# A change to a kernel

A Trainium2 kernel in raw Bass. Each change is traced through the code before it is run; then its result is given, and at the end why.

## The inputs

From the reference program:

~~~python
kernel_name = 'mk_gnn_preln_d2_gnn_r32_db7d26'
~~~

The reference program's inputs, by name, type and shape:

~~~text
x: float32 [96, 1024]
src: int32 [1632]
dst: int32 [1632]
edge_type_5: int32 [1632]
edge_type_8: int32 [1632]
L0_gnn_edge_type_weights: float32 [4]
L0_gnn_wq: float32 [1024, 1024]
L0_gnn_bq: float32 [1024]
L0_gnn_wk: float32 [1024, 1024]
L0_gnn_bk: float32 [1024]
L0_gnn_wv: float32 [1024, 1024]
L0_gnn_bv: float32 [1024]
L0_gnn_wiq: float32 [1024, 1024]
L0_gnn_biq: float32 [1024]
L0_gnn_wik: float32 [1024, 1024]
L0_gnn_bik: float32 [1024]
L0_gnn_wiv: float32 [1024, 1024]
L0_gnn_biv: float32 [1024]
L0_gnn_wo: float32 [1024, 1024]
L0_gnn_bo: float32 [1024]
L1_gnn_weight: float32 [8, 1024, 1024]
L1_gnn_root: float32 [1024, 1024]
L1_gnn_bias: float32 [1024]
L1_gnn_w_gate: float32 [2048, 1024]
L1_gnn_b_gate: float32 [1024]
~~~

## The kernel

This version passes the check below.

~~~python
from contextlib import ExitStack
import numpy as np
import concourse.bass as bass
from concourse import mybir
F32 = mybir.dt.float32
F32R = mybir.dt.float32r
F16 = mybir.dt.float16
I32 = mybir.dt.int32
ALU = mybir.AluOpType
ACT = mybir.ActivationFunctionType
AX = mybir.AxisListType
P = 128
LN_EPS = 1e-5
NO_EDGE = -1e30
WQ, WK, WIQ, WIK, WV, WIV, WO, ROOT, REL0 = range(9)
RELATIONS = 8
WG_X, WG_U = REL0 + RELATIONS, REL0 + RELATIONS + 1
PIECES = 4
SEQUENCE = [WQ, WK, WIQ, WIK, WV, WIV, WO, ROOT, WG_X, *range(REL0, REL0 + RELATIONS), WG_U]
KINDS = [0, 2, 1, 3]
SLOTS = 12
def pieces_ahead(n):
    m = SEQUENCE[n // 4]
    return {WQ: 4, WK: 4, WIQ: 5, WIK: 5, WV: 6, WIV: 7, WO: 8, ROOT: 10}.get(m, SLOTS)
B_Q, B_K, B_IQ, B_IK, B_V, B_IV, B_O, B_U, B_Z = range(9)
TAKEN = [WQ, WK, WIQ, WIK, WV, WIV, WO, REL0 + RELATIONS - 1]
def gnn_kernel(nc, x, weights, biases, edge_columns, edge_rows, type_weights, out):
    N, D = x.shape
    C = D // P
    HALF = D // 2
    CH = C // 2
    R = RELATIONS
    HEADS = 16
    HD = D // HEADS
    HH = HEADS // 2
    HQ = HH // 2
    EP = edge_columns.shape[0]
    EC = edge_columns.shape[1] // 4
    E = EP * EC
    BANK_CHUNKS = EC // 4
    SCALE = float(HD) ** -0.5
    N_PIECES = PIECES * len(SEQUENCE)
    TW = N * CH
    NB = biases.shape[0]
    assert D == 1024 and N % 32 == 0 and N <= P and EC == 16 and EP <= P
    assert weights.shape[0] == N_PIECES
    with ExitStack() as ctx:
        def sb(name, shape, dt=F32):
            return ctx.enter_context(nc.sbuf_tensor(name, shape, dt))
        def sem(name):
            return ctx.enter_context(nc.semaphore(name))
        raw = sb("raw", [P, SLOTS, CH * HALF])
        x_sb = sb("x_sb", [N, D])
        rows = sb("rows", [N, D])
        v2 = sb("v2", [P, D])
        out_rows = sb("out_rows", [N, D])
        hT = sb("hT", [P, C * N])
        qT = sb("qT", [P, C * N])
        kT = sb("kT", [P, C * N])
        q2T = sb("q2T", [P, C * N])
        k2T = sb("k2T", [P, C * N])
        xT = sb("xT", [P, C * N])
        uT = sb("uT", [P, C * N])
        gateT = sb("gateT", [P, C * N])
        baseT = sb("baseT", [P, C * N])
        outT = sb("outT", [P, C * N])
        mean = sb("mean", [P, C, R * N])
        centredT, squareT, h2T = qT, q2T, kT
        chunk_sum = k2T[:, 0:4 * N].rearrange("p (t n) -> p t n", n=N)
        x1_diag, x1_scale = k2T[0:N, 4 * N:5 * N], k2T[:, 5 * N:6 * N]
        inv_width = sb("inv_width", [P, HD])
        rT = uT
        scale_diag, scale_all = k2T[0:N, 0:N], k2T[:, N:2 * N]
        attn = sb("attn", [N, HEADS * N])
        attnT = sb("attnT", [N, HEADS * N])
        msgs = [sb(f"msgs_{s}", [N, D], F32R) for s in ("high", "low")]
        counts = sb("counts", [N, R * N], F32R)
        per_count = sb("per_count", [P, R * N])
        bias_rows = sb("bias_rows", [NB * C, P])
        bias_cols = sb("bias_cols", [P, NB * C])
        ident = sb("ident", [P, P])
        ones = sb("ones", [P, P], F32R)
        pow_args = sb("pow_args", [N, 2])
        stats = sb("stats", [N, 2, 6])
        ones_f = sb("ones_f", [N, P])
        moments = sb("moments", [N, 4])
        row_max = sb("row_max", [N, HEADS])
        row_sum = sb("row_sum", [N, HEADS])
        row_inv = sb("row_inv", [N, HEADS])
        edge_i = sb("edge_i", [EP, 4 * EC], I32)
        edge_f = sb("edge_f", [EP, 4 * EC])
        edge_tmp = sb("edge_tmp", [EP, 6 * EC])
        key_mul = sb("key_mul", [2, EP], F16)
        node_iota = sb("node_iota", [EP, R * N], F16)
        src_hot = sb("src_hot", [EP, EC, N], F16)
        dst_hot = sb("dst_hot", [EP, EC, N], F16)
        base_i = sb("base_i", [EP, EC], I32)
        tw_in = sb("tw_in", [N, 4])
        tw = sb("tw", [N, 16])
        mask = sb("mask", [N, N])
        mask_t = sb("mask_t", [N, 4, N])
        code_i = sb("code_i", [N, N], I32)
        code_f = sb("code_f", [N, N])
        code_m = sb("code_m", [N, 2, N])
        row_i = mean[0:2, :, :].rearrange("p c n -> p (c n)").bitcast(I32)[:, 0:E]
        row_h = out_rows[0:2, :].bitcast(F16)[:, 0:E]
        iota_i = per_count[0:EP, :].bitcast(I32)
        same_key = v2[0:EP, :].bitcast(F16)[:, 0:EC * EP].rearrange("p (c e) -> p c e", e=EP)
        rel_hot = mean[0:EP, :, :].rearrange("p c n -> p (c n)").bitcast(F16)[:, 0:EC * R * N]\
            .rearrange("p (e n) -> p e n", n=R * N)
        acc = [ctx.enter_context(nc.psum_tensor(f"acc{i}", [P, 2, HALF], F32)) for i in range(2)]
        turn = ctx.enter_context(nc.psum_tensor("turn", [P, 2, HALF], F32))
        side = ctx.enter_context(nc.psum_tensor("side", [P, 2, HALF], F32))
        x_landed = [sem(f"x_landed{b}") for b in range(2)]
        bias_landed = sem("bias_landed")
        rows_landed = sem("rows_landed")
        edges_landed = sem("edges_landed")
        types_landed = sem("types_landed")
        raw_landed = [sem(f"raw_landed{s}") for s in range(SLOTS)]
        out_landed = sem("out_landed")
        piece_used = sem("piece_used")
        consts_ready = sem("consts_ready")
        vec = sem("vec")
        pool = sem("pool")
        x_turned = sem("x_turned")
        x_biased = sem("x_biased")
        bias_turned = sem("bias_turned")
        bias_ready = sem("bias_ready")
        moments_ready = sem("moments_ready")
        scale_ready = sem("scale_ready")
        diag_ready = sem("diag_ready")
        scale_shown = sem("scale_shown")
        scale_taken = sem("scale_taken")
        h_scaled = sem("h_scaled")
        normed = sem("normed")
        h_turned = sem("h_turned")
        h_ready = sem("h_ready")
        taken = sem("taken")
        edges_ready = sem("edges_ready")
        row_ready = sem("row_ready")
        iota_made = sem("iota_made")
        iota_ready = sem("iota_ready")
        keys_shown = sem("keys_shown")
        keys_compared = sem("keys_compared")
        same_masked = sem("same_masked")
        dup_found = sem("dup_found")
        code_ready = sem("code_ready")
        src_hot_ready = sem("src_hot_ready")
        dst_equal = sem("dst_equal")
        dst_hot_ready = sem("dst_hot_ready")
        rel_hot_ready = sem("rel_hot_ready")
        codes_shown = sem("codes_shown")
        codes_taken = sem("codes_taken")
        code_decoded = sem("code_decoded")
        type_w_ready = sem("type_w_ready")
        soft = sem("soft")
        mask_ready = sem("mask_ready")
        counted = sem("counted")
        counts_taken = sem("counts_taken")
        totals_shown = sem("totals_shown")
        totals_taken = sem("totals_taken")
        per_count_ready = sem("per_count_ready")
        scores_shown = sem("scores_shown")
        scores_taken = sem("scores_taken")
        max_ready = sem("max_ready")
        shifted = sem("shifted")
        exp_ready = sem("exp_ready")
        inv_ready = sem("inv_ready")
        probs_ready = sem("probs_ready")
        attn_turned = sem("attn_turned")
        attn_taken = sem("attn_taken")
        v2_turned = sem("v2_turned")
        v2_ready = sem("v2_ready")
        mixed = sem("mixed")
        mix_ready = sem("mix_ready")
        rows_turned = sem("rows_turned")
        chunks_summed = sem("chunks_summed")
        mean_shown = sem("mean_shown")
        centred = sem("centred")
        r_ready = sem("r_ready")
        squared = sem("squared")
        squares_summed = sem("squares_summed")
        var_shown = sem("var_shown")
        var_ready = sem("var_ready")
        x1_diag_ready = sem("x1_diag_ready")
        x1_scale_shown = sem("x1_scale_shown")
        h2_ready = sem("h2_ready")
        root_taken = sem("root_taken")
        msgs_high = sem("msgs_high")
        msgs_low = sem("msgs_low")
        sums_shown = sem("sums_shown")
        mean_ready = sem("mean_ready")
        tanh_ready = sem("tanh_ready")
        gate_ready = sem("gate_ready")
        z_taken = sem("z_taken")
        z_shown = sem("z_shown")
        out_made = sem("out_made")
        out_turned = sem("out_turned")
        out_ready = sem("out_ready")
        out_first = sem("out_first")
        def edges(k):
            return edge_f[:, k * EC:(k + 1) * EC]
        src_f, dst_f, type5_f, type8_f = (edges(k) for k in range(4))
        tmp = [edge_tmp[:, k * EC:(k + 1) * EC] for k in range(6)]
        key_f, rel_key_f, code_e, base_f, dup_f, zero_f = tmp
        def first_piece(m):
            return PIECES * SEQUENCE.index(m)
        def done_at(m, b):
            return first_piece(m) + 3 + b
        def taken_at(m, b):
            return 2 * TAKEN.index(m) + b + 1
        def bank(t, b):
            return t[:, b, 0:TW]
        def half(t, b):
            return t[:, b * TW:(b + 1) * TW]
        def cols(t, b):
            return t[:, b * HALF:(b + 1) * HALF]
        def fourth(t, q):
            return t[:, q * D // 4:(q + 1) * D // 4]
        def h_turn(q):
            return (turn, acc[1])[q // 2][:, q % 2, 0:2 * N]
        def by_chunk(ap):
            return ap.rearrange("p (c n) -> p c n", n=N)
        def bias_of(m, b):
            at = m * C + b * CH
            return bias_cols[:, at:at + CH].rearrange("p (c a) -> p c a", a=1).to_broadcast([P, CH, N])
        block = ctx.enter_context(nc.Block())
        @block.sync
        def _(sp):
            def fetch(n):
                where = PIECES * SEQUENCE[n // PIECES] + KINDS[n % PIECES]
                ahead = pieces_ahead(n)
                if n >= ahead:
                    sp.wait_ge(piece_used, n - ahead + 1)
                sp.dma_start(raw[:, n % SLOTS, :], weights[where]).then_inc(raw_landed[n % SLOTS], 16)
            sp.dma_start(cols(x_sb, 0), cols(x, 0)).then_inc(x_landed[0], 16)
            for n in range(N_PIECES):
                fetch(n)
            sp.wait_ge(out_ready, 1)
            sp.dma_start(out[:, D - P:D], out_rows[:, D - P:D]).then_inc(out_landed, 16)
            sp.wait_ge(out_landed, 48)
        @block.gpsimd
        def _(gp):
            own = [0]
            def step(ins):
                own[0] += 1
                ins.then_inc(pool, 1)
                gp.wait_ge(pool, own[0])
            step(gp.memset(ident[:, :], 0.0))
            gp.affine_select(out=ident[:, :], in_=ident[:, :], compare_op=ALU.not_equal, fill=1.0, base=0,
                             pattern=[[-1, P]], channel_multiplier=1).then_inc(consts_ready, 1)
            gp.memset(ones[:, :].bitcast(F32), 1.0).then_inc(consts_ready, 1)
            gp.memset(ones_f[:, :], 1.0).then_inc(consts_ready, 1)
            gp.memset(inv_width[:, :], 1.0 / D).then_inc(consts_ready, 1)
            gp.memset(pow_args[:, 0:1], LN_EPS).then_inc(consts_ready, 1)
            gp.memset(pow_args[:, 1:2], -0.5).then_inc(consts_ready, 1)
            gp.iota(iota_i, [[1, R * N]], base=0, channel_multiplier=0).then_inc(iota_made, 1)
            gp.wait_ge(consts_ready, 6)
            def inverse_root():
                gp.tensor_tensor(moments[:, 3:4], moments[:, 2:3], pow_args[:, 1:2],
                                 ALU.pow).then_inc(scale_ready, 1)
            gp.wait_ge(moments_ready, 1)
            step(gp.tensor_tensor(moments[:, 2:3], moments[:, 1:2], pow_args[:, 0:1], ALU.add))
            inverse_root()
            step(gp.memset(key_mul[:, :], 1.0))
            gp.memset(key_mul[0:1, :], float(N)).then_inc(edges_ready, 1)
            gp.wait_ge(edges_landed, 16)
            step(gp.tensor_copy(edge_f[:, :], edge_i[:, :]))
            step(gp.tensor_scalar(zero_f, src_f, float(N), None, ALU.mult))
            gp.tensor_tensor(key_f, zero_f, dst_f, ALU.add).then_inc(edges_ready, 1)
            step(gp.tensor_scalar(dup_f, type8_f, float(N), None, ALU.mult))
            gp.tensor_tensor(rel_key_f, dup_f, dst_f, ALU.add).then_inc(edges_ready, 1)
            step(gp.tensor_scalar(zero_f, type5_f, 0.0, 4.0, ALU.is_equal, ALU.mult))
            step(gp.tensor_tensor(code_e, type5_f, zero_f, ALU.add))
            step(gp.iota(base_i[:, :], [[8, EC]], base=8, channel_multiplier=0))
            step(gp.tensor_copy(base_f, base_i[:, :]))
            step(gp.tensor_tensor(code_e, code_e, base_f, ALU.add))
            gp.wait_ge(keys_compared, 4)
            gp.affine_select(out=same_key[:, :, :], in_=same_key[:, :, :], compare_op=ALU.is_gt, fill=0.0,
                             base=0, pattern=[[0, EC], [1, EP]], channel_multiplier=-1).then_inc(same_masked, 1)
            gp.wait_ge(dup_found, 1)
            step(gp.tensor_scalar(zero_f, dup_f, 0.0, None, ALU.is_equal))
            gp.tensor_tensor(code_e, code_e, zero_f, ALU.mult).then_inc(code_ready, 1)
            gp.wait_ge(code_decoded, 1)
            gp.wait_ge(type_w_ready, 1)
            step(gp.tensor_scalar(code_m[:, 0, :], code_f[:, :], 0.0, 4.0, ALU.is_equal, ALU.mult))
            step(gp.tensor_tensor(code_m[:, 1, :], code_m[:, 0, :], ident[0:N, 0:N], ALU.mult))
            step(gp.tensor_tensor(code_m[:, 0, :], code_f[:, :], code_m[:, 1, :], ALU.add))
            gp.tensor_scalar(mask[:, :], code_m[:, 0, :], 0.0, NO_EDGE, ALU.is_equal, ALU.mult).then_inc(pool, 1)
            for k in range(4):
                gp.tensor_scalar(mask_t[:, k, :], code_m[:, 0, :], float(k + 1), tw[:, 12 + k:13 + k],
                                 ALU.is_equal, ALU.mult).then_inc(pool, 1)
            own[0] += 5
            gp.wait_ge(pool, own[0])
            for k in range(3):
                step(gp.tensor_tensor(mask[:, :], mask[:, :], mask_t[:, k, :], ALU.add))
            gp.tensor_tensor(mask[:, :], mask[:, :], mask_t[:, 3, :], ALU.add).then_inc(mask_ready, 1)
            gp.wait_ge(var_ready, 1)
            inverse_root()
        @block.scalar
        def _(act):
            act.dma_start(cols(x_sb, 1), cols(x, 1)).then_inc(x_landed[1], 16)
            act.dma_start(bias_rows[:, :], biases.rearrange("m (c p) -> (m c) p", p=P)).then_inc(bias_landed, 16)
            act.dma_start(row_i, edge_rows).then_inc(rows_landed, 16)
            act.dma_start(edge_i[:, :], edge_columns).then_inc(edges_landed, 16)
            act.dma_start(tw_in[:, :], type_weights.to_broadcast([N, 4])).then_inc(types_landed, 16)
            act.wait_ge(bias_turned, 1)
            act.activation(bias_cols[:, :], acc[1][:, 1, 0:NB * C], ACT.Copy).then_inc(bias_ready, 1)
            for q in range(4):
                act.wait_ge(h_turned, q + 1)
                act.activation(rT[:, 2 * q * N:2 * (q + 1) * N], h_turn(q), ACT.Copy).then_inc(h_ready, 1)
            act.wait_ge(rows_landed, 16)
            act.activation(row_h, row_i, ACT.Copy).then_inc(row_ready, 1)
            act.wait_ge(iota_made, 1)
            act.activation(node_iota[:, :], iota_i, ACT.Copy).then_inc(iota_ready, 1)
            act.wait_ge(types_landed, 16)
            act.activation(tw[:, 0:4], tw_in[:, :], ACT.Abs).then_inc(soft, 1)
            act.activation(tw[:, 8:12], tw_in[:, :], ACT.Relu).then_inc(soft, 1)
            act.wait_ge(soft, 2)
            act.activation(tw[:, 4:8], tw[:, 0:4], ACT.Exp, scale=-1.0).then_inc(soft, 1)
            act.wait_ge(soft, 3)
            act.activation(tw[:, 0:4], tw[:, 4:8], ACT.Ln, bias=1.0).then_inc(soft, 1)
            def exponentials(h):
                act.wait_ge(shifted, h + 1)
                span = attn[:, h * HH * N:(h + 1) * HH * N]
                act.activation(span, span, ACT.Exp).then_inc(exp_ready, 1)
            def take_attn(h):
                act.wait_ge(attn_turned, h + 1)
                act.activation(attnT[:, h * HH * N:(h + 1) * HH * N].rearrange("p (b m) -> p b m", b=2),
                               (side, turn)[h][0:N, :, 0:HQ * N], ACT.Copy).then_inc(attn_taken, 1)
            def take_v2(b):
                act.wait_ge(v2_turned, b + 1)
                act.activation(cols(v2, b)[0:N, :], turn[0:N, b, :], ACT.Copy).then_inc(v2_ready, 1)
            def take_mix(b):
                act.wait_ge(mixed, b + 1)
                act.activation(half(hT, b), bank(turn, b), ACT.Copy).then_inc(mix_ready, 1)
            exponentials(0)
            exponentials(1)
            take_attn(0)
            take_attn(1)
            take_v2(0)
            take_v2(1)
            take_mix(0)
            take_mix(1)
            for b in range(2):
                act.wait_ge(centred, b + 1)
                act.activation(half(hT, b), half(centredT, b), ACT.Relu).then_inc(r_ready, 1)
            for b in range(2):
                act.activation(half(squareT, b), half(centredT, b), ACT.Square).then_inc(squared, 1)
            act.wait_ge(counted, EC)
            for b in range(2):
                act.activation(half(counts, b), side[0:N, b, 0:TW], ACT.Copy).then_inc(counts_taken, 1)
            act.wait_ge(totals_shown, 1)
            act.activation(per_count[:, :].rearrange("p (b n) -> p b n", b=2), side[:, :, 0:TW],
                           ACT.Copy).then_inc(totals_taken, 1)
            for b in range(2):
                act.wait_ge(rows_turned, b + 1)
                act.activation(cols(msgs[0], b), turn[0:N, b, :], ACT.Copy).then_inc(msgs_high, 1)
            for b in range(2):
                act.wait_ge(taken, taken_at(TAKEN[-1], b))
                act.activation(half(gateT, b), half(uT, b), ACT.Tanh).then_inc(tanh_ready, 1)
            act.wait_ge(out_turned, 1)
            act.activation(cols(out_rows, 0), turn[0:N, 0, :], ACT.Copy).then_inc(out_first, 1)
            act.wait_ge(out_first, 1)
            act.dma_start(cols(out, 0), cols(out_rows, 0)).then_inc(out_landed, 16)
            act.wait_ge(out_turned, 2)
            act.activation(out_rows[:, HALF:D - P], turn[0:N, 1, 0:3 * P], ACT.Copy).then_inc(out_first, 1)
            act.wait_ge(out_first, 2)
            act.dma_start(out[:, HALF:D - P], out_rows[:, HALF:D - P]).then_inc(out_landed, 16)
            act.wait_ge(out_landed, 48)
        @block.vector
        def _(dve):
            own = [0]
            def step(ins):
                own[0] += 1
                ins.then_inc(vec, 1)
                dve.wait_ge(vec, own[0])
            def take(m, b, dst, bias):
                dve.wait_ge(piece_used, done_at(m, b))
                a = acc[1 if SEQUENCE.index(m) % 2 or m >= ROOT else 0]
                dve.tensor_tensor(by_chunk(half(dst, b)), by_chunk(bank(a, b)), bias_of(bias, b),
                                  ALU.add).then_inc(taken, 1)
            def take_both(m, dst, bias):
                for b in range(2):
                    take(m, b, dst, bias)
            def aggregate():
                own[0] += 2
                dve.wait_ge(vec, own[0])
                return dve.bn_aggr(moments[:, 0:2], stats[:, :, :])
            for b in range(2):
                dve.wait_ge(x_landed[b], 16)
                dve.bn_stats(stats[:, b, :], cols(x_sb, b)).then_inc(vec, 1)
            aggregate().then_inc(moments_ready, 1)
            dve.wait_ge(moments_ready, 1)
            for q in range(4):
                dve.tensor_scalar(fourth(rows, q), fourth(x_sb, q), moments[:, 0:1], 0.0,
                                  ALU.subtract, ALU.max).then_inc(normed, 1)
            dve.wait_ge(scale_ready, 1)
            dve.tensor_scalar(scale_diag[:, :], ident[0:N, 0:N], moments[:, 3:4], None,
                              ALU.mult).then_inc(diag_ready, 1)
            dve.wait_ge(bias_ready, 1)
            for b in range(2):
                dve.wait_ge(x_turned, b + 1)
                dve.tensor_tensor(by_chunk(half(xT, b)), by_chunk(bank(side, b)), bias_of(B_O, b),
                                  ALU.add).then_inc(x_biased, 1)
            def compare_keys(r):
                dve.wait_ge(keys_shown, r + 1)
                if r == 0:
                    dve.wait_ge(edges_ready, 2)
                shown = (turn, side)[r]
                for b in range(2):
                    c = (2 * r + b) * BANK_CHUNKS
                    key = key_f[:, c:c + BANK_CHUNKS].rearrange("p (c a) -> p c a", a=1)
                    dve.tensor_tensor(same_key[:, c:c + BANK_CHUNKS, :],
                                      shown[0:EP, b, 0:BANK_CHUNKS * EP].rearrange("p (c e) -> p c e", e=EP),
                                      key.to_broadcast([EP, BANK_CHUNKS, EP]),
                                      ALU.is_equal).then_inc(keys_compared, 1)
            def one_hot(dst, node, done):
                dve.tensor_tensor(dst[:, :, :],
                                  node_iota[:, 0:N].rearrange("p (a n) -> p a n", a=1).to_broadcast([EP, EC, N]),
                                  node.rearrange("p (c a) -> p c a", a=1).to_broadcast([EP, EC, N]),
                                  ALU.is_equal).then_inc(done, 1)
            compare_keys(0)
            compare_keys(1)
            dve.wait_ge(scale_shown, 1)
            dve.tensor_copy(scale_all[:, :], acc[1][:, 0, 0:N]).then_inc(scale_taken, 1)
            dve.wait_ge(scale_taken, 1)
            scale_of_chunks = scale_all[:, :].rearrange("p (a n) -> p a n", a=1).to_broadcast([P, CH, N])
            dve.wait_ge(h_ready, 4)
            for b in range(2):
                dve.tensor_tensor(by_chunk(half(hT, b)), by_chunk(half(rT, b)), scale_of_chunks,
                                  ALU.mult).then_inc(h_scaled, 1)
            def take_scaled(m, b, dst, bias):
                dve.wait_ge(piece_used, done_at(m, b))
                step(dve.tensor_tensor(by_chunk(half(dst, b)), by_chunk(bank(acc[0], b)), scale_of_chunks, ALU.mult))
                dve.tensor_tensor(by_chunk(half(dst, b)), by_chunk(half(dst, b)), bias_of(bias, b),
                                  ALU.add).then_inc(taken, 1)
            dve.wait_ge(iota_ready, 1)
            one_hot(src_hot, src_f, src_hot_ready)
            one_hot(dst_hot, dst_f, dst_equal)
            take_scaled(WQ, 0, qT, B_Q)
            dve.wait_ge(same_masked, 1)
            dve.tensor_reduce(dup_f, same_key[:, :, :], AX.X, ALU.max).then_inc(dup_found, 1)
            take_scaled(WQ, 1, qT, B_Q)
            dve.wait_ge(code_ready, 1)
            dve.wait_ge(dst_equal, 1)
            dve.tensor_tensor(dst_hot[:, :, :], dst_hot[:, :, :],
                              code_e.rearrange("p (c a) -> p c a", a=1).to_broadcast([EP, EC, N]),
                              ALU.mult).then_inc(dst_hot_ready, 1)
            take_both(WK, kT, B_K)
            def take_codes(r):
                dve.wait_ge(codes_shown, r + 1)
                dve.tensor_reduce(code_m[:, r, :],
                                  (side, turn)[r][0:N, :, 0:TW].rearrange("p b (c d) -> p d b c", d=N), AX.XY,
                                  ALU.max).then_inc(codes_taken, 1)
            def rel_one_hot(c):
                dve.tensor_scalar(rel_hot[:, c, :], node_iota[:, :], rel_key_f[:, c:c + 1], None,
                                  ALU.is_equal).then_inc(rel_hot_ready, 1)
            take_codes(0)
            take_codes(1)
            dve.wait_ge(codes_taken, 2)
            step(dve.tensor_tensor(code_i[:, :], code_m[:, 0, :], code_m[:, 1, :], ALU.max))
            step(dve.tensor_scalar(code_i[:, :], code_i[:, :], 7, None, ALU.bitwise_and))
            dve.tensor_copy(code_f[:, :], code_i[:, :]).then_inc(code_decoded, 1)
            dve.wait_ge(soft, 4)
            dve.tensor_tensor(tw[:, 12:16], tw[:, 0:4], tw[:, 8:12], ALU.add).then_inc(type_w_ready, 1)
            dve.wait_ge(edges_ready, 3)
            for c in range(EC // 2):
                rel_one_hot(c)
            take_both(WIQ, q2T, B_IQ)
            for c in range(EC // 2, EC):
                rel_one_hot(c)
            take_both(WIK, k2T, B_IK)
            def head_rows(h):
                return attn[:, h * HH * N:(h + 1) * HH * N].rearrange("p (j m) -> p j m", m=N)
            def spread(t, h):
                return t[:, h * HH:(h + 1) * HH].rearrange("p (j a) -> p j a", a=1).to_broadcast([N, HH, N])
            def take_scores(h):
                dve.wait_ge(scores_shown, h + 1)
                for b in range(2):
                    at = (2 * h + b) * HQ * N
                    dve.scalar_tensor_tensor(
                        out=attn[:, at:at + HQ * N].rearrange("p (j m) -> p j m", m=N),
                        in0=(side, turn)[h][0:N, b, 0:HQ * N].rearrange("p (j m) -> p j m", m=N), scalar=SCALE,
                        in1=mask[:, :].rearrange("p (a m) -> p a m", a=1).to_broadcast([N, HQ, N]),
                        op0=ALU.mult, op1=ALU.add).then_inc(scores_taken, 1)
                dve.wait_ge(scores_taken, 2 * h + 2)
                dve.tensor_reduce(row_max[:, h * HH:(h + 1) * HH], head_rows(h), AX.X,
                                  ALU.max).then_inc(max_ready, 1)
                dve.wait_ge(max_ready, h + 1)
                dve.tensor_tensor(head_rows(h), head_rows(h), spread(row_max, h),
                                  ALU.subtract).then_inc(shifted, 1)
            def divide_by_sums(h):
                dve.wait_ge(exp_ready, h + 1)
                span = slice(h * HH, (h + 1) * HH)
                step(dve.tensor_reduce(row_sum[:, span], head_rows(h), AX.X, ALU.add))
                dve.reciprocal(row_inv[:, span], row_sum[:, span]).then_inc(inv_ready, 1)
                dve.wait_ge(inv_ready, h + 1)
                dve.tensor_tensor(head_rows(h), head_rows(h), spread(row_inv, h), ALU.mult).then_inc(probs_ready, 1)
            dve.wait_ge(mask_ready, 1)
            take_scores(0)
            take_scores(1)
            take(WV, 0, qT, B_V)
            divide_by_sums(0)
            take(WV, 1, qT, B_V)
            divide_by_sums(1)
            take_both(WIV, kT, B_IV)
            def sum_chunks(to, src, done):
                dve.tensor_reduce(chunk_sum[:, to, :], src.rearrange("p (c n) -> p n c", n=N), AX.X,
                                  ALU.add).then_inc(done, 1)
            sum_chunks(0, xT, vec)
            own[0] += 1
            for b in range(2):
                dve.wait_ge(piece_used, done_at(WO, b))
                if b == 0:
                    sum_chunks(1, bank(acc[0], b), vec)
                    own[0] += 1
                    dve.wait_ge(vec, own[0])
                    dve.tensor_tensor(chunk_sum[:, 0, :], chunk_sum[:, 0, :], chunk_sum[:, 1, :],
                                      ALU.add).then_inc(chunks_summed, 1)
                else:
                    sum_chunks(2, bank(acc[0], b), chunks_summed)
                dve.tensor_tensor(half(xT, b), bank(acc[0], b), half(xT, b), ALU.add).then_inc(taken, 1)
            dve.wait_ge(taken, taken_at(WO, 1))
            dve.wait_ge(mean_shown, 1)
            for b in range(2):
                dve.tensor_tensor(by_chunk(half(centredT, b)), by_chunk(half(xT, b)),
                                  turn[:, 0, 0:N].rearrange("p (a n) -> p a n", a=1).to_broadcast([P, CH, N]),
                                  ALU.subtract).then_inc(centred, 1)
            dve.wait_ge(squared, 2)
            sum_chunks(3, squareT, squares_summed)
            dve.wait_ge(var_shown, 1)
            dve.tensor_scalar(moments[:, 2:3], turn[0:N, 1, 0:1], LN_EPS, None, ALU.add).then_inc(var_ready, 1)
            dve.wait_ge(scale_ready, 2)
            dve.tensor_scalar(x1_diag[:, :], ident[0:N, 0:N], moments[:, 3:4], None,
                              ALU.mult).then_inc(x1_diag_ready, 1)
            dve.wait_ge(x1_scale_shown, 1)
            step(dve.tensor_copy(x1_scale[:, :], turn[:, 1, 0:N]))
            x1_scales = x1_scale[:, :].rearrange("p (a n) -> p a n", a=1).to_broadcast([P, CH, N])
            dve.wait_ge(r_ready, 2)
            for b in range(2):
                dve.tensor_tensor(by_chunk(half(h2T, b)), by_chunk(half(hT, b)), x1_scales,
                                  ALU.mult).then_inc(h2_ready, 1)
            dve.wait_ge(totals_taken, 1)
            step(dve.tensor_scalar(per_count[:, :], per_count[:, :], 1.0, None, ALU.max))
            def invert_counts(q):
                span = per_count[:, q * 2 * N:(q + 1) * 2 * N]
                dve.reciprocal(span, span).then_inc(per_count_ready, 1)
            def take_root(b):
                dve.wait_ge(piece_used, done_at(ROOT, b))
                step(dve.tensor_tensor(by_chunk(half(uT, b)), by_chunk(bank(acc[1], b)), x1_scales, ALU.mult))
                dve.tensor_tensor(by_chunk(half(uT, b)), by_chunk(half(uT, b)), bias_of(B_U, b),
                                  ALU.add).then_inc(root_taken, 1)
            invert_counts(0)
            for b in range(2):
                dve.wait_ge(msgs_high, b + 1)
                dve.tensor_tensor(cols(msgs[1], b), turn[0:N, b, :], cols(msgs[0], b).bitcast(F32),
                                  ALU.subtract).then_inc(msgs_low, 1)
            take_root(0)
            invert_counts(1)
            take_root(1)
            invert_counts(2)
            invert_counts(3)
            dve.wait_ge(per_count_ready, 4)
            def take_sums(c):
                dve.wait_ge(sums_shown, c + 1)
                for b in range(2):
                    dve.tensor_tensor(mean[:, c, b * TW:(b + 1) * TW], bank((turn, side)[c % 2], b),
                                      half(per_count, b), ALU.mult).then_inc(mean_ready, 1)
            for c in range(C):
                take_sums(c)
            for b in range(2):
                dve.wait_ge(piece_used, done_at(WG_X, b))
                dve.tensor_tensor(by_chunk(half(outT, b)), by_chunk(bank(acc[0], b)), bias_of(B_Z, b),
                                  ALU.add).then_inc(z_taken, 1)
            for b in range(2):
                dve.tensor_tensor(half(baseT, b), half(xT, b), half(h2T, b), ALU.add).then_inc(vec, 1)
            own[0] += 2
            dve.wait_ge(root_taken, 2)
            for b in range(2):
                dve.wait_ge(piece_used, done_at(TAKEN[-1], b))
                dve.tensor_tensor(half(uT, b), bank(acc[1], b), half(uT, b), ALU.add).then_inc(taken, 1)
            dve.wait_ge(z_taken, 2)
            for b in range(2):
                dve.wait_ge(tanh_ready, b + 1)
                step(dve.tensor_tensor(half(gateT, b), half(gateT, b), half(h2T, b), ALU.subtract))
                step(dve.tensor_tensor(half(outT, b), half(gateT, b), half(outT, b), ALU.mult))
                step(dve.tensor_tensor(half(baseT, b), half(baseT, b), half(outT, b), ALU.add))
            def make_out(z, first, chunks):
                span = slice(first * N, (first + chunks) * N)
                step(dve.tensor_tensor(outT[:, span], z, gateT[:, span], ALU.mult))
                dve.tensor_tensor(outT[:, span], outT[:, span], baseT[:, span], ALU.add).then_inc(out_made, 1)
            dve.wait_ge(piece_used, done_at(WG_U, 0))
            make_out(bank(acc[0], 0), 0, CH)
            dve.wait_ge(z_shown, 1)
            make_out(acc[0][:, 1, 0:2 * N], CH, 2)
            dve.wait_ge(z_shown, 2)
            make_out(side[:, 0, 0:N], CH + 2, 1)
            dve.wait_ge(z_shown, 3)
            make_out(side[:, 1, 0:N], CH + 3, 1)
            dve.wait_ge(out_turned, 3)
            dve.tensor_copy(out_rows[:, D - P:D], acc[1][0:N, 0, 0:P]).then_inc(out_ready, 1)
        @block.tensor
        def _(pe):
            def piece(n, moving, a, opens=True, closes=True):
                s, kind = n % SLOTS, KINDS[n % PIECES]
                b, k0 = kind // 2, CH * (kind % 2)
                pe.wait_ge(raw_landed[s], 16 * (n // SLOTS + 1))
                for c in range(CH):
                    for k in range(CH):
                        for g in range(2):
                            at = k * HALF + c * P + g * HD
                            mm = pe.matmul(a[g * HD:(g + 1) * HD, b, c * N:(c + 1) * N], raw[:, s, at:at + HD],
                                           moving(k0 + k), start=opens and k0 == 0 and c == 0 and k == 0,
                                           stop=closes and k0 > 0 and c == CH - 1 and k == CH - 1)
                mm.then_inc(piece_used, 1)
            def of(t):
                return lambda k: t[:, k * N:(k + 1) * N]
            def turn_rows(dst, b, src, done):
                for c in range(CH):
                    t = pe.transpose(dst[:, b, c * N:(c + 1) * N],
                                     src[:, (b * CH + c) * P:(b * CH + c + 1) * P], ident[0:N, 0:N])
                t.then_inc(done, 1)
            def turn_columns(dst, b, src, done):
                for c in range(CH):
                    t = pe.transpose(dst[0:N, b, c * P:(c + 1) * P],
                                     src[:, (b * CH + c) * N:(b * CH + c + 1) * N], ident[:, :])
                t.then_inc(done, 1)
            def show_keys(r):
                if r == 0:
                    pe.wait_ge(edges_ready, 1)
                    pe.wait_ge(row_ready, 1)
                else:
                    pe.wait_ge(x_biased, 2)
                w = BANK_CHUNKS * EP
                for b in range(2):
                    mm = pe.matmul((turn, side)[r][0:EP, b, 0:w], key_mul[:, :],
                                   row_h[:, (2 * r + b) * w:(2 * r + b + 1) * w], start=True, stop=True)
                mm.then_inc(keys_shown, 1)
            def show_codes(r):
                if r == 0:
                    pe.wait_ge(keys_compared, 4)
                    pe.wait_ge(src_hot_ready, 1)
                    pe.wait_ge(dst_hot_ready, 1)
                for j in range(EC // 2):
                    c = r * EC // 2 + j
                    mm = pe.matmul((side, turn)[r][0:N, j // CH, (j % CH) * N:(j % CH + 1) * N], src_hot[:, c, :],
                                   dst_hot[:, c, :], start=True, stop=True)
                mm.then_inc(codes_shown, 1)
            def count(c):
                if c == 0:
                    pe.wait_ge(attn_taken, 1)
                    pe.wait_ge(rel_hot_ready, EC)
                for b in range(2):
                    mm = pe.matmul(side[0:N, b, 0:TW], src_hot[:, c, :], rel_hot[:, c, b * TW:(b + 1) * TW],
                                   start=c == 0, stop=c == EC - 1)
                mm.then_inc(counted, 1)
            def show_scores(h):
                pe.wait_ge(taken, taken_at(WIK, h))
                if h == 0:
                    pe.wait_ge(codes_taken, 2)
                for j in range(HQ):
                    for odd in range(2):
                        rows_ = slice(odd * HD, (odd + 1) * HD)
                        at = slice((h * HQ + j) * N, (h * HQ + j + 1) * N)
                        mm = pe.matmul((side, turn)[h][0:N, odd, j * N:(j + 1) * N], q2T[rows_, at], k2T[rows_, at],
                                       start=True, stop=True)
                mm.then_inc(scores_shown, 1)
            def turn_attn(h):
                pe.wait_ge(probs_ready, h + 1)
                for j in range(HH):
                    t = pe.transpose((side, turn)[h][0:N, j // HQ, (j % HQ) * N:(j % HQ + 1) * N],
                                     attn[:, (h * HH + j) * N:(h * HH + j + 1) * N], ident[0:N, 0:N])
                t.then_inc(attn_turned, 1)
            def turn_v2(b):
                pe.wait_ge(taken, taken_at(WIV, b))
                if b == 0:
                    pe.wait_ge(attn_taken, 2)
                turn_columns(turn, b, kT, v2_turned)
            def mix_values(h):
                pe.wait_ge(v2_ready, h + 1)
                for j in range(HQ):
                    for odd in range(2):
                        head = h * HH + 2 * j + odd
                        at = (h * HH + odd * HQ + j) * N
                        mm = pe.matmul(turn[odd * HD:(odd + 1) * HD, h, j * N:(j + 1) * N],
                                       v2[0:N, head * HD:(head + 1) * HD], attnT[:, at:at + N],
                                       start=True, stop=True)
                mm.then_inc(mixed, 1)
            pe.wait_ge(consts_ready, 1)
            for b in range(2):
                pe.wait_ge(x_landed[b], 16)
                turn_rows(side, b, x_sb, x_turned)
            pe.wait_ge(bias_landed, 16)
            pe.transpose(acc[1][:, 1, 0:NB * C], bias_rows[:, :], ident[0:NB * C, 0:NB * C]).then_inc(bias_turned, 1)
            for q in range(4):
                pe.wait_ge(normed, q + 1)
                if q == 3:
                    pe.wait_ge(bias_ready, 1)
                for c in range(2):
                    t = pe.transpose(h_turn(q)[:, c * N:(c + 1) * N], rows[:, (2 * q + c) * P:(2 * q + c + 1) * P],
                                     ident[0:N, 0:N])
                t.then_inc(h_turned, 1)
            n = first_piece(WQ)
            pe.wait_ge(h_ready, 2)
            piece(n, of(rT), acc[0])
            show_keys(0)
            show_keys(1)
            pe.wait_ge(diag_ready, 1)
            pe.wait_ge(h_ready, 4)
            pe.matmul(acc[1][:, 0, 0:N], ones_f[:, :], scale_diag[:, :], start=True, stop=True).then_inc(scale_shown, 1)
            piece(n + 1, of(rT), acc[0])
            piece(n + 2, of(rT), acc[0])
            piece(n + 3, of(rT), acc[0])
            n = first_piece(WK)
            pe.wait_ge(h_scaled, 2)
            pe.wait_ge(scale_taken, 1)
            for j in range(PIECES):
                piece(n + j, of(hT), acc[1])
            show_codes(0)
            show_codes(1)
            n = first_piece(WIQ)
            pe.wait_ge(taken, taken_at(WQ, 0))
            piece(n, of(qT), acc[0])
            pe.wait_ge(taken, taken_at(WQ, 1))
            piece(n + 1, of(qT), acc[0])
            piece(n + 2, of(qT), acc[0])
            piece(n + 3, of(qT), acc[0])
            n = first_piece(WIK)
            pe.wait_ge(taken, taken_at(WK, 0))
            piece(n, of(kT), acc[1])
            pe.wait_ge(taken, taken_at(WK, 1))
            piece(n + 1, of(kT), acc[1])
            piece(n + 2, of(kT), acc[1])
            piece(n + 3, of(kT), acc[1])
            n = first_piece(WV)
            pe.wait_ge(taken, taken_at(WIQ, 1))
            piece(n, of(hT), acc[0])
            show_scores(0)
            show_scores(1)
            piece(n + 1, of(hT), acc[0])
            piece(n + 2, of(hT), acc[0])
            piece(n + 3, of(hT), acc[0])
            n = first_piece(WIV)
            pe.wait_ge(taken, taken_at(WV, 0))
            piece(n, of(qT), acc[1])
            piece(n + 1, of(qT), acc[1])
            turn_attn(0)
            turn_attn(1)
            pe.wait_ge(taken, taken_at(WV, 1))
            piece(n + 2, of(qT), acc[1])
            piece(n + 3, of(qT), acc[1])
            turn_v2(0)
            for c in range(0, 3):
                count(c)
            turn_v2(1)
            mix_values(0)
            for c in range(3, 5):
                count(c)
            n = first_piece(WO)
            pe.wait_ge(mix_ready, 1)
            piece(n, of(hT), acc[0])
            mix_values(1)
            piece(n + 1, of(hT), acc[0])
            pe.wait_ge(mix_ready, 2)
            piece(n + 2, of(hT), acc[0])
            piece(n + 3, of(hT), acc[0])
            def average(to, part, first, last):
                for g in range(2):
                    mm = pe.matmul(to[g * HD:(g + 1) * HD, :], inv_width[:, :], chunk_sum[:, part, :], start=first,
                                   stop=last)
                return mm
            pe.wait_ge(chunks_summed, 1)
            average(turn[:, 0, 0:N], 0, True, False)
            count(5)
            pe.wait_ge(chunks_summed, 2)
            average(turn[:, 0, 0:N], 2, False, True).then_inc(mean_shown, 1)
            for c in range(6, EC):
                count(c)
            def sum_messages(c):
                if c == 0:
                    pe.wait_ge(msgs_low, 2)
                    pe.wait_ge(counts_taken, 2)
                elif c == 1:
                    pe.wait_ge(totals_taken, 1)
                else:
                    pe.wait_ge(mean_ready, 2 * (c - 1))
                for s in range(2):
                    for b in range(2):
                        mm = pe.matmul(bank((turn, side)[c % 2], b), msgs[s][:, c * P:(c + 1) * P], half(counts, b),
                                       start=s == 0, stop=s == 1)
                mm.then_inc(sums_shown, 1)
            n = first_piece(ROOT)
            pe.wait_ge(r_ready, 1)
            piece(n, of(hT), acc[1])
            pe.wait_ge(squares_summed, 1)
            pe.matmul(turn[0:N, 1, 0:1], chunk_sum[:, 3, :], inv_width[:, 0:1], start=True,
                      stop=True).then_inc(var_shown, 1)
            piece(n + 1, of(hT), acc[1])
            pe.wait_ge(x1_diag_ready, 1)
            pe.matmul(turn[:, 1, 0:N], ones_f[:, :], x1_diag[:, :], start=True, stop=True).then_inc(x1_scale_shown, 1)
            pe.wait_ge(counts_taken, 2)
            for b in range(2):
                mm = pe.matmul(bank(side, b), ones[0:N, :], half(counts, b), start=True, stop=True)
            mm.then_inc(totals_shown, 1)
            pe.wait_ge(r_ready, 2)
            piece(n + 2, of(hT), acc[1])
            for b in range(2):
                pe.wait_ge(h2_ready, b + 1)
                turn_columns(turn, b, h2T, rows_turned)
            piece(n + 3, of(hT), acc[1])
            n = first_piece(WG_X)
            for j in range(PIECES):
                piece(n + j, of(h2T), acc[0])
                sum_messages(2 * j)
                sum_messages(2 * j + 1)
            def of_mean(r):
                return lambda k: mean[:, k, r * N:(r + 1) * N]
            for r in range(R):
                n = first_piece(REL0 + r)
                for j in range(PIECES):
                    if r == 0 and j < 2:
                        pe.wait_ge(root_taken, j + 1)
                    if r == 0 and j % 2 == 0:
                        pe.wait_ge(mean_ready, C if j == 0 else 2 * C)
                    piece(n + j, of_mean(r), acc[1], opens=r == 0, closes=r == R - 1)
            def gate_piece(n):
                s, kind = n % SLOTS, KINDS[n % PIECES]
                b, k0 = kind // 2, CH * (kind % 2)
                pe.wait_ge(raw_landed[s], 16 * (n // SLOTS + 1))
                for c in range(CH):
                    alone = b == 1 and c >= 2
                    z = side[:, c - 2, 0:N] if alone else acc[0][:, b, c * N:(c + 1) * N]
                    for k in range(CH):
                        for g in range(2):
                            at = k * HALF + c * P + g * HD
                            mm = pe.matmul(z[g * HD:(g + 1) * HD, :], raw[:, s, at:at + HD], of(uT)(k0 + k),
                                           start=k0 == 0 and k == 0 and (c == 0 or alone),
                                           stop=k0 > 0 and k == CH - 1 and (alone or c == (CH - 1, 1)[b]))
                    if b == 1 and k0 > 0 and c > 0:
                        mm.then_inc(z_shown, 1)
                if not (b == 1 and k0 > 0):
                    mm.then_inc(piece_used, 1)
            n = first_piece(WG_U)
            for j in range(PIECES):
                if j % 2 == 0:
                    pe.wait_ge(taken, taken_at(TAKEN[-1], j // 2))
                if j < 2:
                    pe.wait_ge(z_taken, j + 1)
                gate_piece(n + j)
            pe.wait_ge(out_made, 1)
            turn_columns(turn, 0, outT, out_turned)
            pe.wait_ge(out_made, 3)
            for c in range(3):
                t = pe.transpose(turn[0:N, 1, c * P:(c + 1) * P], outT[:, (CH + c) * N:(CH + c + 1) * N], ident[:, :])
            t.then_inc(out_turned, 1)
            pe.wait_ge(out_made, 4)
            pe.transpose(acc[1][0:N, 0, 0:P], outT[:, (C - 1) * N:C * N], ident[:, :]).then_inc(out_turned, 1)
def kernel(**inputs):
    import concourse.bacc as _bacc
    from concourse.bass_utils import run_bass_kernel_spmd as _run
    a = {k: np.asarray(v) for k, v in inputs.items()}
    gate = a["L1_gnn_w_gate"]
    D = gate.shape[1]
    mats = [a[f"L0_gnn_{n}"].T for n in ("wq", "wk", "wiq", "wik", "wv", "wiv", "wo")]
    mats += [a["L1_gnn_root"], *a["L1_gnn_weight"], gate[D:], gate[:D]]
    w = np.stack(mats).reshape(len(mats), 2, D // P // 2, P, 2, D // 2)
    w = w.transpose(0, 4, 1, 3, 2, 5).reshape(len(mats) * PIECES, P, -1)
    names = ["L0_gnn_bq", "L0_gnn_bk", "L0_gnn_biq", "L0_gnn_bik", "L0_gnn_bv", "L0_gnn_biv", "L0_gnn_bo",
             "L1_gnn_bias", "L1_gnn_b_gate"]
    E = a["src"].shape[0]
    chunks = 16
    edge_columns = np.concatenate([a[n].reshape(chunks, E // chunks).T
                                   for n in ("src", "dst", "edge_type_5", "edge_type_8")], axis=1)
    arrays = {
        "x": a["x"],
        "weights": w,
        "biases": np.stack([a[n] for n in names]),
        "edge_columns": edge_columns,
        "edge_rows": np.stack([a["src"], a["dst"]]),
        "type_weights": a["L0_gnn_edge_type_weights"].reshape(1, -1),
    }
    arrays = {f"in_{k}": np.ascontiguousarray(v) for k, v in arrays.items()}
    nc = _bacc.Bacc("TRN2", target_bir_lowering=False, num_devices=1)
    args = [nc.dram_tensor(k, v.shape, mybir.dt.from_np(v.dtype), kind="ExternalInput").ap()
            for k, v in arrays.items()]
    out = nc.dram_tensor("out", a["x"].shape, F32, kind="ExternalOutput").ap()
    gnn_kernel(nc, *args, out)
    r = _run(nc, [arrays], core_ids=[0])
    return r.results[0]["out"]
~~~

## The check

Each version is built for the chip and then run in the instruction-level simulator with its race detector on. The run must end, and the outputs must be finite and agree with the reference within bounds. A version can fail by a data race, a semaphore race, a deadlock, NaN or inf, wrong values, a read of memory that it has not written, or a refusal by the build. The simulator fills memory that was never written with NaN and refuses most reads of bytes that still belong to an earlier tile. The race detector takes semaphore waits and drains, with what follows from them, as order. Queue order serves between TensorE's matmuls and transposes, except in the row-tile case below; on another engine it does not order a compute instruction's write after an earlier compute instruction's read, whatever the distance. It also counts as data races, when nothing orders them, two engines on one PSUM bank and 32-partition quadrant, reads included; two matmuls from different row tiles of one tiling mode into one bank and quadrant; and two Pool instructions in which different Q7 cores both read or both write the same 16 partitions, the cores being counted from each operand's start partition. A wait on an engine's compute instruction covers its earlier compute instructions. Most reads of SBUF or PSUM bytes last written under another tensor's name are refused, padding included.

## Change 1, to the kernel above

~~~diff
--- before.py
+++ after.py
@@ -198,6 +198,7 @@
         out_turned = sem("out_turned")
         out_ready = sem("out_ready")
         out_first = sem("out_first")
+        out_last = sem("out_last")
         def edges(k):
             return edge_f[:, k * EC:(k + 1) * EC]
         src_f, dst_f, type5_f, type8_f = (edges(k) for k in range(4))
@@ -236,7 +237,9 @@
             sp.dma_start(cols(x_sb, 0), cols(x, 0)).then_inc(x_landed[0], 16)
             for n in range(N_PIECES):
                 fetch(n)
-            sp.wait_ge(out_ready, 1)
+            sp.wait_ge(out_first, 2)
+            sp.dma_start(cols(out, 0), cols(out_rows, 0)).then_inc(out_landed, 16)
+            sp.wait_ge(out_last, 1)
             sp.dma_start(out[:, D - P:D], out_rows[:, D - P:D]).then_inc(out_landed, 16)
             sp.wait_ge(out_landed, 48)
         @block.gpsimd
@@ -360,12 +363,10 @@
                 act.wait_ge(taken, taken_at(TAKEN[-1], b))
                 act.activation(half(gateT, b), half(uT, b), ACT.Tanh).then_inc(tanh_ready, 1)
             act.wait_ge(out_turned, 1)
-            act.activation(cols(out_rows, 0), turn[0:N, 0, :], ACT.Copy).then_inc(out_first, 1)
-            act.wait_ge(out_first, 1)
-            act.dma_start(cols(out, 0), cols(out_rows, 0)).then_inc(out_landed, 16)
+            act.activation(fourth(out_rows, 0), turn[0:N, 0, 0:D // 4], ACT.Copy).then_inc(out_first, 1)
             act.wait_ge(out_turned, 2)
-            act.activation(out_rows[:, HALF:D - P], turn[0:N, 1, 0:3 * P], ACT.Copy).then_inc(out_first, 1)
-            act.wait_ge(out_first, 2)
+            act.activation(out_rows[:, HALF:D - P], turn[0:N, 1, 0:3 * P], ACT.Copy).then_inc(out_ready, 1)
+            act.wait_ge(out_ready, 1)
             act.dma_start(out[:, HALF:D - P], out_rows[:, HALF:D - P]).then_inc(out_landed, 16)
             act.wait_ge(out_landed, 48)
         @block.vector
@@ -598,8 +599,10 @@
             make_out(side[:, 0, 0:N], CH + 2, 1)
             dve.wait_ge(z_shown, 3)
             make_out(side[:, 1, 0:N], CH + 3, 1)
+            dve.wait_ge(out_turned, 1)
+            dve.tensor_copy(fourth(out_rows, 1), acc[1][0:N, 1, 0:D // 4]).then_inc(out_first, 1)
             dve.wait_ge(out_turned, 3)
-            dve.tensor_copy(out_rows[:, D - P:D], acc[1][0:N, 0, 0:P]).then_inc(out_ready, 1)
+            dve.tensor_copy(out_rows[:, D - P:D], acc[1][0:N, 0, 0:P]).then_inc(out_last, 1)
         @block.tensor
         def _(pe):
             def piece(n, moving, a, opens=True, closes=True):
@@ -849,7 +852,10 @@
                     pe.wait_ge(z_taken, j + 1)
                 gate_piece(n + j)
             pe.wait_ge(out_made, 1)
-            turn_columns(turn, 0, outT, out_turned)
+            for c in range(CH):
+                t = pe.transpose((turn[0:N, 0, :], acc[1][0:N, 1, :])[c // 2][:, (c % 2) * P:(c % 2 + 1) * P],
+                                 outT[:, c * N:(c + 1) * N], ident[:, :])
+            t.then_inc(out_turned, 1)
             pe.wait_ge(out_made, 3)
             for c in range(3):
                 t = pe.transpose(turn[0:N, 1, c * P:(c + 1) * P], outT[:, (CH + c) * N:(CH + c + 1) * N], ident[:, :])
~~~

### Trace

1. The diff, hunk by hunk.
- Hunk 1 adds the semaphore `out_last`.
- Hunk 2 (SP): waits `out_first >= 2` and stores `cols(out_rows, 0)`. It then waits `out_last >= 1` in place of `out_ready` and stores the last 128 columns. It touches `out_landed`.
- Hunk 3 (ScalarE): copies `turn[0:N, 0, 0:256]` to `fourth(out_rows, 0)` and increments `out_first`. The first DMA and its wait are removed. The second copy now increments `out_ready`, and ScalarE waits on `out_ready`.
- Hunk 4 (VectorE): adds a wait `out_turned >= 1` and a copy `acc[1][0:N, 1, 0:256]` to `fourth(out_rows, 1)` that increments `out_first`. The last copy now increments `out_last`.
- Hunk 5 (TensorE): `turn_columns(turn, 0, outT, ...)` becomes four transposes, split between `turn` bank 0 and `acc[1]` bank 1.

2. Constants. D = 1024, C = 8, CH = 4, HALF = 512, D // 4 = 256. Each PSUM tensor is `[P, 2, 512]` fp32, so index `b` is one 2 KiB bank. Four tensors fill the eight banks, and no allocation changes.

3. The new transpose loop.
- c=0: `turn[0:N, 0, 0:128]`, source `outT[:, 0:N]`.
- c=1: `turn[0:N, 0, 128:256]`, source `outT[:, N:2N]`.
- c=2: `acc[1][0:N, 1, 0:128]`, source `outT[:, 2N:3N]`.
- c=3: `acc[1][0:N, 1, 128:256]`, source `outT[:, 3N:4N]`.

Output columns 0 to 255 come from chunks 0 and 1, and columns 256 to 511 from chunks 2 and 3. ScalarE writes `out_rows[:, 0:256]` and VectorE writes `out_rows[:, 256:512]`, each from a `[N, 256]` source, so the column mapping matches the old one. The sources are covered by `pe.wait_ge(out_made, 1)`, incremented by `make_out(bank(acc[0], 0), 0, CH)`, which writes `outT[:, 0:4N]`. The last transpose (c=3) carries the `out_turned` increment.

4. Is `acc[1]` bank 1 free when TensorE writes it at c=2? Its earlier users:
- The relation matmuls with b=1, earlier on the TensorE queue with full 128-row tiles.
- VectorE's read `dve.tensor_tensor(half(uT, b), bank(acc[1], b), half(uT, b), ALU.add).then_inc(taken, 1)` for b=1, which brings `taken` to `taken_at(TAKEN[-1], 1)` = 2·7+1+1 = 16.

In the WG_U loop, at j=2 TensorE runs `pe.wait_ge(taken, taken_at(TAKEN[-1], j // 2))`, which is `taken >= 16`. That wait stands before the new transposes, so the write follows the read. Earlier readers, among them `take_root(1)` and ScalarE's bias and `h_turn(3)` copies, are covered by `taken >= 16`, `root_taken >= 2`, `bias_ready` and `h_ready >= 4`. `turn` bank 0 was written at this same point by the old code. Its last reader, `take_sums(6)`, precedes `mean_ready >= 16`, which TensorE waits for at r=0, j=2.

5. Do stale accumulation bits spoil the transposes into `acc[1]` bank 1? The relation group left partial sums there with the written-bits set. The Trainium skill's page "PSUM — Partial Sum Buffer" states that several transposes packed into one bank, each with the first-matmul flag, are fine because nothing accumulates. The `transpose` call takes no start argument and is the same call that writes `acc[1][0:N, 0, 0:P]` over the relation sums of bank 0, and `turn` banks over message sums, without accumulating. VectorE reads only columns 0 to 255 of partitions 0 to N−1, exactly the bytes that c=2 and c=3 write under the name `acc1`.

6. Two engines on one bank, after `out_turned` = 1.
- ScalarE reads `turn` bank 0. TensorE's remaining writes go to `turn` bank 1 (three transposes) and `acc[1]` bank 0 (last transpose). VectorE never reads `turn` in the tail.
- VectorE reads `acc[1]` bank 1 after `dve.wait_ge(out_turned, 1)`. TensorE's last transpose writes `acc[1][0:N, 0, 0:P]`, which is bank 0, a different bank. Nothing writes bank 1 again.
- ScalarE reads `turn` bank 1 after `out_turned >= 2`. The only later TensorE write is to `acc[1]` bank 0.
- VectorE reads `acc[1]` bank 0 after `out_turned >= 3`, the increment on that transpose itself.

Each bank has one writer followed by one waiting reader.

7. Neighbours of the new VectorE copy. Before it stands `make_out(side[:, 1, 0:N], CH + 3, 1)`, which writes `outT` and reads `baseT`. The copy touches neither tensor. After it stands the copy into `out_rows[:, 896:1024]`, disjoint from 256:512. The copy has one PSUM input and an fp32 SBUF output, legal for VectorE.

8. Earlier use of `out_rows`. `row_h = out_rows[0:2, :].bitcast(F16)[:, 0:E]` is written by ScalarE and read by TensorE in `show_keys`. If E is large enough it reaches columns 256 to 511, which VectorE now overwrites. VectorE waits on `out_turned >= 1`, an increment on a later TensorE instruction, which covers the `show_keys` reads. ScalarE's write of `row_h` precedes them through `pe.wait_ge(row_ready, 1)`. Both orders follow by semaphores.

9. Semaphore counts.
- `out_first`: one increment from ScalarE and one from VectorE, total 2. Could different increments meet a wait? The only wait left is `sp.wait_ge(out_first, 2)`. Both ScalarE waits on it (`1` and `2`) were removed. The full count needs both copies, and `cols(out_rows, 0)` = 0:512 is exactly their union.
- `out_ready`: one increment, ScalarE's second copy. One wait, ScalarE's own, before its DMA of columns 512:896. SP's old wait is gone.
- `out_last`: one increment from VectorE and one wait on SP, before the DMA of 896:1024.
- `out_landed`: two SP DMAs and one ScalarE DMA give 3·16 = 48. Both waits are at 48, the full total, and no wait sits at an intermediate value. The page "DMA: Bandwidth & Descriptors" warns about partial counts on a shared semaphore, which a wait for the whole sum avoids.
- `out_turned`: still three TensorE increments in order, waited for at 1, 2 and 3.

The removed `act.wait_ge(out_first, 1)` only guarded the removed DMA. ScalarE's two copies write disjoint columns from different banks.

10. Is there a cycle? VectorE's new wait `out_turned >= 1` needs `out_made >= 1`, which VectorE issued earlier. TensorE's gate pieces, which raise `z_shown` to 3, all precede `pe.wait_ge(out_made, 1)`. All four `out_made` increments are issued before the new VectorE wait, so TensorE reaches `out_turned` = 3. SP finishes its fetches (last wait `piece_used >= 71 − 12 + 1` = 60) before waiting on `out_first`, so no weight piece is held back. The three stores cover 0:512, 512:896 and 896:1024 of `out`, disjoint and complete.

11. Weighing. No step led to a fault. The riskiest new access is TensorE's write into `acc[1][0:N, 1, 0:256]`, a bank VectorE read for the relation sums. It is closed by `pe.wait_ge(taken, taken_at(TAKEN[-1], j // 2))` at j=2. Next is the two-producer `out_first`, closed by the single wait at 2. The forecast is that this version passes.

Verdict before the run: it passes the check (chance of passing: 90 in 100).

### Result

The version passed the check. It also gave the right result on a Trainium2 chip.

## Why change 1 passed

A near version failed with a data race:

~~~text
PsumBankConflict: PSUM bank conflict (core 0): Activation READ(turn) and the earlier DVE READ(turn) both use PSUM bank 4, partitions 0-31, and nothing orders them: the earlier instruction is DVE instruction #133 and engine Activation is only synchronized with DVE instructions through #126.
Prior Instruction I-574 : DVE TensorCopy wait:S[out_turned]>=1 out=[dt.float32@out_rows_set+256:[[1024, 96], [1, 256]]] in=[dt.float32@turn_set+256:[[1024, 96], [1, 256]]]  update:S[out_first]++1
[cut]
~~~

From that version to this one:

~~~diff
--- before.py
+++ after.py
@@ -601,5 +601,5 @@
             make_out(side[:, 1, 0:N], CH + 3, 1)
             dve.wait_ge(out_turned, 1)
-            dve.tensor_copy(fourth(out_rows, 1), turn[0:N, 0, D // 4:HALF]).then_inc(out_first, 1)
+            dve.tensor_copy(fourth(out_rows, 1), acc[1][0:N, 1, 0:D // 4]).then_inc(out_first, 1)
             dve.wait_ge(out_turned, 3)
             dve.tensor_copy(out_rows[:, D - P:D], acc[1][0:N, 0, 0:P]).then_inc(out_last, 1)
@@ -853,5 +853,8 @@
                 gate_piece(n + j)
             pe.wait_ge(out_made, 1)
-            turn_columns(turn, 0, outT, out_turned)
+            for c in range(CH):
+                t = pe.transpose((turn[0:N, 0, :], acc[1][0:N, 1, :])[c // 2][:, (c % 2) * P:(c % 2 + 1) * P],
+                                 outT[:, c * N:(c + 1) * N], ident[:, :])
+            t.then_inc(out_turned, 1)
             pe.wait_ge(out_made, 3)
             for c in range(3):
~~~

The change splits the evacuation of output columns 0 to 511 between ScalarE and VectorE, both released by `out_turned` reaching 1 with no wait between them. The easiest break was to leave both halves in one bank. The near version did that: it kept `turn_columns(turn, 0, outT, out_turned)` and VectorE read `turn[0:N, 0, D // 4:HALF]`. The message names this DVE read (I-574, `turn_set+256`, 256 columns) and an Activation read of `turn` in bank 4, partitions 0-31. That read is likely `act.activation(fourth(out_rows, 0), turn[0:N, 0, 0:D // 4], ACT.Copy)`. The columns were disjoint; the bank was shared.

The rule comes from the message and from the Trainium skill's page "PSUM — Partial Sum Buffer", which agree: two engines on one bank and quadrant collide, read against read and disjoint columns included.

The line that holds is the selector `(turn[0:N, 0, :], acc[1][0:N, 1, :])[c // 2]`. Chunks 0 and 1 go to `turn` bank 0, read by ScalarE alone; chunks 2 and 3 go to `acc[1]` bank 1, read by VectorE alone. VectorE's earlier read of that bank is ordered by `pe.wait_ge(taken, taken_at(TAKEN[-1], j // 2))`, 16 at j=2. The original kernel was safe because ScalarE copied all of `turn[0:N, 0, :]`. The near version on a chip: not run.

The trace in hindsight. No step's words are false. Step 6 decided it: one waiting reader per bank in the tail, with VectorE absent from `turn`, which is the pair the near version's message reports. Step 4's counts hold: `taken` 16, `mean_ready` 16. Step 5 rested on the flag that `transpose` sets, which the code does not print; the right result in the simulator and on the chip settles that the transposes overwrote the relation sums in `acc[1]` bank 1. Step 8 left E open; the semaphore chain it gave holds for any E. Step 11 ranked the write into `acc[1]` bank 1 riskiest, not the two readers.

To carry over. When one PSUM evacuation is split between ScalarE and VectorE behind the same semaphore value, check that the two reads fall in different banks or quadrants, since disjoint columns of one bank still collide. Then check that the newly borrowed bank's last reader is waited on before TensorE writes it.
